# A change to a kernel

A Trainium2 kernel in raw Bass. Each change is traced through the code before it is run; then its result is given, and at the end why.

## The inputs

The reference program's inputs, by name, type and shape:

~~~text
x: float32 [32, 32, 256]
cond_2048: float32 [32, 256]
L0_cond_W_ih: float32 [256, 768]
L0_cond_W_hh: float32 [256, 768]
L0_cond_b_ih: float32 [768]
L0_cond_b_hh: float32 [768]
L0_ffn_w_router: float32 [256, 128]
L0_ffn_w_gate: float32 [256, 1024]
L0_ffn_w_up: float32 [256, 1024]
L0_ffn_w_down: float32 [128, 256]
L0_ffn_amplitudes: float32 [128, 8, 2]
L0_ffn_expert_scale: float32 [128]
L0_ffn_shared_w_gate: float32 [256, 256]
L0_ffn_shared_w_up: float32 [256, 256]
L0_ffn_shared_w_down: float32 [256, 256]
~~~

## The kernel

This version passes the check below.

~~~python
from contextlib import ExitStack
import concourse.bass as bass
from concourse import mybir
F32 = mybir.dt.float32
F32R = mybir.dt.float32r
BF16 = mybir.dt.bfloat16
ALU = mybir.AluOpType
ACT = mybir.ActivationFunctionType
B, T, D = 32, 32, 256
P = 128
Q = 32
NJ = P // Q
FJ = D // NJ
KB = D // P
TC = P // B
NC = T // TC
E, K, I = 128, 8, 128
TOPK, EPS = 4, 1e-8
UW = 256
NU = K * I // UW + 1
NB = 3
LOWEST, HIGHEST = -3.0e38, 3.0e38
HN, R, Z, IN = 0, FJ, 2 * FJ, 3 * FJ
WARM = 13
SKEW = 2
EARLY = [2, 3, 4, 5, 6, 7, 8, 11, 12, 15, 16, 19, 20, 23, 24, 27, 28, 31]
EARLY_SHARES = [[0, 1], [2, 3, 4], [5, 6, 7], [8, 9, 10], [11, 12, 13], [14, 15, 16, 17]]
EARLY_BANK = [0, 1, 2, 0, 1, 2, 0, 3, 4]
KEEP_EARLY = {0: [0], 1: [1], 2: [2], 3: [3, 4], 4: [5], 5: [6], 11: [7], 12: [8]}
X_PARTS = [(0, 4), (4, 8), (8, 16), (16, 24), (24, 32)]
TURN_X = {1: 2, 2: 3, 4: 4}
HI_AT = [(0, 0), (0, 0), (0, 2), (2, 4), (4, 6), (6, 8), (8, 10)]
LO_VECTOR_AT = [[], [], [], [(2, 0)], [(2, 1)], [(4, 0), (4, 1)], [(5, 0), (5, 1)]]
LO_POOL_AT = [[], [], [0], [1], [3], [6], [7], [8], [9]]
NE = len(EARLY)
def build(nc, x, cond, w_ih, w_hh, b_ih, b_hh, w_router, w_gate, w_up, w_down, amplitudes, expert_scale,
          sw_gate, sw_up, sw_down, out):
    with ExitStack() as ctx:
        def sb(name, shape, dt=F32):
            return ctx.enter_context(nc.sbuf_tensor(name, shape, dt))
        def bank(name):
            return ctx.enter_context(nc.psum_tensor(name, [P, 512], F32))
        def sem(name):
            return ctx.enter_context(nc.semaphore(name))
        whh = sb("whh", [P, KB, 3 * D])
        wih = sb("wih", [P, KB, 3 * D])
        wraw = sb("wraw", [P, KB, 2, UW * NU])
        whi = sb("whi", [P, KB, 2, UW * NU], F32R)
        wlo = sb("wlo", [P, KB, 2, UW * NU], F32R)
        rraw = sb("rraw", [P, KB, E])
        wrouter = sb("wrouter", [P, KB, 2, E], F32R)
        draw = sb("draw", [P, 3, D])
        dhi_w = sb("dhi_w", [P, 3, D], F32R)
        dlo_w = sb("dlo_w", [P, 3, D], F32R)
        bi4 = sb("bi4", [NJ, 3, FJ])
        bh4 = sb("bh4", [NJ, 3, FJ])
        bsum = sb("bsum", [NJ, 4 * FJ])
        bias = sb("bias", [P, 4 * FJ])
        early = sb("early", [P, NE, 4 * FJ])
        empty = sb("empty", [P, 2 * P], BF16)
        pick4 = sb("pick4", [NJ, NJ, Q])
        ident = sb("ident", [P, P])
        amp = sb("amp", [P, K, 2])
        amp2 = sb("amp2", [P, K, 2])
        pk = sb("pk", [P, K])
        psum_k = sb("psum_k", [P, 1])
        prec = sb("prec", [P, 1])
        scale_e = sb("scale_e", [P, 1])
        mix = sb("mix", [P, K])
        xj = sb("xj", [P, T, FJ])
        xT = sb("xT", [P, KB, T * B])
        xtok = sb("xtok", [P, NC, D])
        h0 = sb("h0", [P, FJ])
        hT0 = sb("hT0", [P, FJ])
        hT = sb("hT", [P, 2, KB, TC, B])
        hThi = sb("hThi", [P, 3, KB, B, TC], F32R)
        hTlo = sb("hTlo", [P, 3, KB, B, TC], F32R)
        hhalf = sb("hhalf", [P, FJ])
        trz = sb("trz", [P, 2 * FJ])
        m = sb("m", [P, FJ])
        pre = sb("pre", [P, FJ])
        sc_mul = sb("sc_mul", [P, FJ, 2])
        sc_add = sb("sc_add", [P, FJ, 2])
        sc_out = sb("sc_out", [P, FJ, 2])
        th = sb("th", [P, 2, UW])
        p1 = sb("p1", [P, 2, UW])
        q = sb("q", [P, 2, K * I])
        shared = sb("shared", [P, 2, 2 * I])
        lx = sb("lx", [P, E + TOPK])
        v8 = sb("v8", [P, 8])
        keys = sb("keys", [P, 8])
        negmax = sb("negmax", [P, 1])
        ex = sb("ex", [P, E])
        exsum = sb("exsum", [P, 1])
        marked = sb("marked", [P, E + TOPK])
        em = sb("em", [P, E])
        sum4 = sb("sum4", [P, 1])
        den = sb("den", [P, 1])
        rec = sb("rec", [P, 1])
        emT = sb("emT", [P, P])
        coef = sb("coef", [P, 2, K])
        qc = sb("qc", [P, K * I])
        half = sb("half", [P, 4 * I])
        quarter = sb("quarter", [P, 2 * I])
        mixed = sb("mixed", [P, I])
        dhi = sb("dhi", [P, 2, 3, P], F32R)
        dlo = sb("dlo", [P, 2, 3, P], F32R)
        ot = sb("ot", [P, 2, D])
        gates = [bank("gates0"), bank("gates1")]
        unit_bank = [bank(f"unit{n}") for n in range(NB)]
        route = bank("route")
        turned = bank("turned")
        down = bank("down")
        LOGITS, EMT, COEF = slice(0, 2 * E), slice(2 * E, 3 * E), slice(3 * E, 3 * E + K)
        last_turned, last_down = gates[1], gates[0]
        first_z_bank = unit_bank[1]
        early_bank = unit_bank + [turned, down]
        scaled_up = qc[:, 0:2 * UW].rearrange("p (n c) -> p n c", n=2)
        ld_bias = sem("ld_bias")
        ld_wih = [sem(f"ld_wih{s}") for s in range(KB)]
        ld_whh = sem("ld_whh")
        ld_z = sem("ld_z")
        ld_h0 = sem("ld_h0")
        ld_x_first = sem("ld_x_first")
        ld_xj = [None, None] + [sem(f"ld_xj{n}") for n in range(2, len(X_PARTS))]
        ld_x = [sem(f"ld_x{pair}") for pair in range(NC // 2)]
        ld_amp = sem("ld_amp")
        ld_scale = sem("ld_scale")
        ld_routed = [sem(f"ld_routed{pair}") for pair in range(2)]
        ld_shared = sem("ld_shared")
        ld_router = sem("ld_router")
        ld_down = sem("ld_down")
        zeroed = sem("zeroed")
        const_ready = sem("const_ready")
        omz_ready = sem("omz_ready")
        empty_ready = sem("empty_ready")
        lx_ready = sem("lx_ready")
        tail_mix = sem("tail_mix")
        bias_step = sem("bias_step")
        mix_step = sem("mix_step")
        x_raised = sem("x_raised")
        x_turned = sem("x_turned")
        bias_raised = sem("bias_raised")
        bias_ready = sem("bias_ready")
        early_raised = sem("early_raised")
        early_ready = sem("early_ready")
        early_hn = sem("early_hn")
        gates_loaded = sem("gates_loaded")
        w_hi = sem("w_hi")
        w_lo = sem("w_lo")
        w_lo_pool = sem("w_lo_pool")
        gates_ready = sem("gates_ready")
        first_z = sem("first_z")
        first_r = sem("first_r")
        rz_ready = sem("rz_ready")
        m_ready = sem("m_ready")
        pre_ready = sem("pre_ready")
        n_ready = sem("n_ready")
        blend_ready = sem("blend_ready")
        h_ready = sem("h_ready")
        hT_ready = sem("hT_ready")
        hhalf_ready = sem("hhalf_ready")
        hThi_ready = sem("hThi_ready")
        hTlo_ready = sem("hTlo_ready")
        logits_ready = sem("logits_ready")
        unit_ready = sem("unit_ready")
        th_ready = sem("th_ready")
        p1_ready = sem("p1_ready")
        q_ready = sem("q_ready")
        max_ready = sem("max_ready")
        keys_ready = sem("keys_ready")
        den_ready = sem("den_ready")
        rec_ready = sem("rec_ready")
        topk_step = sem("topk_step")
        ex_ready = sem("ex_ready")
        emT_turned = sem("emT_turned")
        emT_ready = sem("emT_ready")
        coef_psum = sem("coef_psum")
        coef_ready = sem("coef_ready")
        pool_mix = sem("pool_mix")
        turned_ready = sem("turned_ready")
        up_scaled = sem("up_scaled")
        dhi_ready = sem("dhi_ready")
        dlo_ready = sem("dlo_ready")
        dlo_last = sem("dlo_last")
        down_ready = sem("down_ready")
        out_ready = sem("out_ready")
        stored = [sem("stored0"), sem("stored1")]
        TOPK_STEPS = 2
        MIX_STEPS = 5
        PIECES = [(u, s) for u in range(NU) for s in range(KB)]
        LO_VECTOR = sum(LO_VECTOR_AT, [])
        LO_POOL = sum(LO_POOL_AT, [])
        LAST = NC - 1
        block = ctx.enter_context(nc.Block())
        def pairs(w):
            return w.rearrange("(p s) n -> p s n", s=KB)
        def natural(tile, columns):
            return tile[:, columns].rearrange("p (c s) -> p c s", s=KB)
        def by_block(tile, a):
            return tile[:, :, a].rearrange("p (s c) -> p c s", s=KB)
        def unit_order(p):
            return list(range(NU)) if p < NC - 1 else [NU - 1] + list(range(NU - 1))
        def load_xj(queue, n, blocks=range(NJ)):
            t0, t1 = X_PARTS[n]
            for j in blocks:
                queue.dma_start(xj[Q * j:Q * (j + 1), t0:t1, :], x[:, t0:t1, FJ * j:FJ * (j + 1)]).then_inc(ld_xj[n], 16)
        def load_wih(queue, s):
            queue.dma_start(wih[:, s, :].rearrange("p (g c) -> p g c", g=3)[:, 0:3:2, :],
                            pairs(w_ih)[:, s, :].rearrange("p (g c) -> p g c", g=3)[:, 0:3:2, :]).then_inc(ld_wih[s], 16)
        def load_x(queue, c0, c1):
            for c in range(c0, c1):
                queue.dma_start(xtok[:, c, :], x.rearrange("b (c t) d -> b c t d", t=TC)[:, c]).then_inc(ld_x[c // 2] if c else ld_x_first, 16)
        def x_block(t, s):
            return xT[:, s, B * t:B * (t + 1)]
        @block.sync
        def _(sp):
            load_x(sp, 0, 1)
            load_wih(sp, 1)
            sp.dma_start(whh[:, :, 0:D], pairs(w_hh)[:, :, 2 * D:3 * D]).then_inc(ld_whh, 16)
            sp.dma_start(whh[:, :, D:2 * D], pairs(w_hh)[:, :, 0:D]).then_inc(ld_whh, 16)
            sp.dma_start(wih[:, :, D:2 * D], pairs(w_ih)[:, :, D:2 * D]).then_inc(ld_z, 16)
            sp.dma_start(whh[:, :, 2 * D:3 * D], pairs(w_hh)[:, :, D:2 * D]).then_inc(ld_z, 16)
            load_x(sp, 1, 2)
            sp.wait_ge(ld_wih[1], 16)
            def load_routed(pair, a, w):
                cols = slice(2 * UW * pair, 2 * UW * (pair + 1))
                sp.dma_start(wraw[:, :, a, cols], pairs(w)[:, :, cols]).then_inc(ld_routed[pair], 16)
            load_routed(0, 0, w_gate)
            load_xj(sp, 2)
            sp.dma_start(rraw[:, :, :], pairs(w_router)).then_inc(ld_router, 16)
            load_routed(0, 1, w_up)
            load_xj(sp, 3)
            load_xj(sp, 4)
            load_routed(1, 0, w_gate)
            load_routed(1, 1, w_up)
            sp.wait_ge(hT_ready, 5)
            for a, w in enumerate((sw_gate, sw_up)):
                sp.dma_start(wraw[:, :, a, K * I:K * I + 2 * I], pairs(w))\
                    .then_inc(ld_shared, 16)
            sp.dma_start(draw[:, 0, :], w_down).then_inc(ld_down, 16)
            sp.dma_start(draw[:, 1:3, :], sw_down.rearrange("(s p) n -> p s n", p=P)).then_inc(ld_down, 16)
            for c in range(2, NC):
                sp.wait_ge(hT_ready, c + 6)
                load_x(sp, c, c + 1)
            def store(p):
                sp.wait_ge(out_ready, p + 1)
                sp.dma_start(out.rearrange("b (c t) d -> c b t d", t=TC)[p], ot[:, p % 2, :])\
                    .then_inc(stored[p % 2], 16)
            for p in range(NC):
                store(p)
            for parity in range(2):
                sp.wait_ge(stored[parity], 16 * (NC // 2))
        @block.gpsimd
        def _(pool):
            pool.wait_ge(zeroed, 2)
            pool.affine_select(out=pick4[:, :, :], in_=pick4[:, :, :], compare_op=ALU.not_equal, fill=1.0,
                               base=0, pattern=[[-1, NJ], [0, Q]], channel_multiplier=1).then_inc(const_ready, 1)
            pool.affine_select(out=ident[:, :], in_=ident[:, :], compare_op=ALU.not_equal, fill=1.0,
                               base=0, pattern=[[-1, P]], channel_multiplier=1).then_inc(const_ready, 1)
            pool.dma_start(amp[:, :, :], amplitudes).then_inc(ld_amp, 16)
            pool.dma_start(scale_e[:, :], expert_scale.rearrange("(e o) -> e o", o=1)).then_inc(ld_scale, 16)
            pool.wait_ge(bias_ready, 1)
            pool.tensor_copy(early[:, :, HN:HN + FJ],
                             bias[:, HN:HN + FJ].rearrange("p (o c) -> p o c", o=1).to_broadcast([P, NE, FJ]))\
                .then_inc(early_hn, 1)
            def halves(t):
                c, k = t // TC, t % TC
                pool.wait_ge(hT_ready, t + 2)
                if k == 0 and c >= 3:
                    pool.wait_ge(unit_ready, NU * (c - 2))
                pool.tensor_copy(hThi[:, c % 3, :, :, k], hT[:, c % 2, :, k, :]).then_inc(hThi_ready, 1)
                pool.wait_ge(hThi_ready, t + 1)
                pool.tensor_tensor(hTlo[:, c % 3, :, :, k], hT[:, c % 2, :, k, :],
                                   hThi[:, c % 3, :, :, k].bitcast(F32), ALU.subtract).then_inc(hTlo_ready, 1)
            def scale_basis(p, part):
                if part == 0:
                    pool.wait_ge(coef_ready, p + 1)
                pool.wait_ge(q_ready, NU * p + 2 * (part + 1))
                ks, cols = slice(K // 2 * part, K // 2 * (part + 1)), slice(K // 2 * I * part, K // 2 * I * (part + 1))
                pool.tensor_tensor(qc[:, cols].rearrange("p (k i) -> p k i", i=I),
                                   q[:, p % 2, cols].rearrange("p (k i) -> p k i", i=I),
                                   coef[:, p % 2, ks].rearrange("p (k o) -> p k o", o=1).to_broadcast([P, K // 2, I]),
                                   ALU.mult).then_inc(pool_mix, 1)
            def add_half(p):
                pool.wait_ge(pool_mix, MIX_STEPS * p + 2)
                pool.tensor_tensor(half[:, :], qc[:, 0:4 * I], qc[:, 4 * I:8 * I], ALU.add).then_inc(pool_mix, 1)
            def add_rest(p):
                pool.wait_ge(pool_mix, MIX_STEPS * p + 3)
                pool.tensor_tensor(quarter[:, :], half[:, 0:2 * I], half[:, 2 * I:4 * I], ALU.add)\
                    .then_inc(pool_mix, 1)
                pool.wait_ge(pool_mix, MIX_STEPS * p + 4)
                if p >= 1:
                    pool.wait_ge(turned_ready, p)
                pool.tensor_tensor(mixed[:, :], quarter[:, 0:I], quarter[:, I:2 * I], ALU.add)\
                    .then_inc(pool_mix, 1)
            def lo_piece(i):
                u, s = PIECES[i]
                cols = slice(UW * u, UW * (u + 1))
                pool.wait_ge(w_hi, i + 2)
                for a in range(2):
                    last = pool.tensor_tensor(wlo[:, s, a, cols], wraw[:, s, a, cols], whi[:, s, a, cols].bitcast(F32),
                                              ALU.subtract)
                last.then_inc(w_lo_pool, 1)
            def lo_down(a):
                pool.wait_ge(w_hi, len(PIECES) + 2)
                pool.tensor_tensor(dlo_w[:, a, :], draw[:, a, :], dhi_w[:, a, :].bitcast(F32), ALU.subtract)\
                    .then_inc(w_lo_pool, 1)
            def mixing(f):
                p, k = f // TC, f % TC
                if p >= 0 and k == 3:
                    scale_basis(p, 0)
                if p >= 1 and k == 0:
                    scale_basis(p - 1, 1)
                if p >= 1 and k == 1:
                    add_half(p - 1)
                if p >= 1 and k == 2:
                    add_rest(p - 1)
            for c in range(NC):
                for k in range(TC):
                    t = TC * c + k
                    halves(t)
                    if t < len(LO_POOL_AT):
                        for i in LO_POOL_AT[t]:
                            lo_piece(i)
                    mixing(t - TC - SKEW)
                    if 0 <= t - len(LO_POOL_AT) < 3:
                        lo_down(t - len(LO_POOL_AT))
            for f in range(T - TC - SKEW, TC * LAST):
                mixing(f)
            scale_basis(LAST - 1, 1)
            add_half(LAST - 1)
            add_rest(LAST - 1)
            scaled = q[:, LAST % 2, :]
            pool.wait_ge(q_ready, NU * LAST + 3)
            pool.tensor_tensor(half[:, 0:2 * I], scaled[:, 0:2 * I], scaled[:, 2 * I:4 * I], ALU.add)\
                .then_inc(tail_mix, 1)
            pool.wait_ge(tail_mix, 1)
            pool.wait_ge(q_ready, NU * LAST + 4)
            pool.tensor_tensor(quarter[:, :], half[:, 0:2 * I], scaled[:, 4 * I:6 * I], ALU.add).then_inc(tail_mix, 1)
        @block.scalar
        def _(act):
            act.dma_start(h0[:, :], cond.rearrange("b (j c) -> j b c", j=NJ)).then_inc(ld_h0, 16)
            load_wih(act, 0)
            for name, dst in ((b_ih, bi4), (b_hh, bh4)):
                act.dma_start(dst[:, :, :], name.rearrange("(g j c) -> j g c", g=3, j=NJ)).then_inc(ld_bias, 16)
            def keep_bias():
                act.wait_ge(bias_raised, 1)
                act.activation(bias[:, :], down[:, 0:4 * FJ], ACT.Copy).then_inc(bias_ready, 1)
            def load_gates(t):
                if t == 2:
                    act.wait_ge(bias_ready, 1)
                if t == EARLY[0]:
                    act.wait_ge(early_hn, 1)
                if t in EARLY:
                    act.wait_ge(early_ready, EARLY.index(t) // 2 + 1)
                act.activation(gates[t % 2][:, 0:4 * FJ], early[:, EARLY.index(t), :] if t in EARLY else bias[:, :],
                               ACT.Copy).then_inc(gates_loaded, 1)
            def tanh_rz(t):
                act.wait_ge(gates_ready, t + 1)
                if t == 0:
                    act.activation(trz[:, 0:FJ], gates[0][:, R:R + FJ], ACT.Tanh, scale=0.5).then_inc(first_r, 1)
                    tanh_n(0)
                    act.wait_ge(first_z, 1)
                    act.activation(trz[:, FJ:2 * FJ], first_z_bank[:, 0:FJ], ACT.Tanh, scale=0.5).then_inc(rz_ready, 1)
                else:
                    act.activation(trz[:, :], gates[t % 2][:, R:R + 2 * FJ], ACT.Tanh, scale=0.5).then_inc(rz_ready, 1)
                act.wait_ge(rz_ready, t + 1)
                act.activation(by_block(sc_mul, 1), natural(trz, slice(FJ, 2 * FJ)), ACT.Copy, bias=0.5, scale=-0.5)\
                    .then_inc(omz_ready, 1)
            def tanh_n(t):
                act.wait_ge(pre_ready, t + 1)
                act.activation(by_block(sc_add, 0), natural(pre, slice(0, FJ)), ACT.Tanh).then_inc(n_ready, 1)
            def hi_router():
                act.wait_ge(ld_router, 16)
                act.activation(wrouter[:, :, 0, :], rraw[:, :, :], ACT.Copy).then_inc(w_hi, 1)
            def hi_pieces(first, end):
                for u, s in PIECES[first:end]:
                    cols = slice(UW * u, UW * (u + 1))
                    act.wait_ge(ld_routed[u // 2] if u < NU - 1 else ld_shared, 16 * 2)
                    act.activation(whi[:, s, :, cols], wraw[:, s, :, cols], ACT.Copy).then_inc(w_hi, 1)
            def hi_down():
                act.wait_ge(ld_down, 32)
                act.activation(dhi_w[:, :, :], draw[:, :, :], ACT.Copy).then_inc(w_hi, 1)
            def tanh_gate(n):
                act.wait_ge(unit_ready, n + 1)
                if n >= 2:
                    act.wait_ge(p1_ready, n - 1)
                act.activation(th[:, n % 2, :], unit_bank[n % NB][:, 0:UW], ACT.Tanh, scale=0.5)\
                    .then_inc(th_ready, 1)
            def topk_keys(p):
                act.wait_ge(max_ready, p + 1)
                act.activation(negmax[:, :], v8[:, 0:1], ACT.Copy, scale=-1.0).then_inc(keys_ready, 1)
                act.activation(keys[:, 0:TOPK], v8[:, 0:TOPK], ACT.Copy).then_inc(keys_ready, 1)
            def topk_den(p):
                act.wait_ge(topk_step, TOPK_STEPS * p + 2)
                act.activation(den[:, :], exsum[:, :], ACT.Identity, bias=sum4[:, :], scale=EPS).then_inc(den_ready, 1)
            def softmax_exp(p):
                act.wait_ge(keys_ready, 2 * p + 2)
                act.activation(ex[:, :], lx[:, 0:E], ACT.Exp, bias=negmax[:, :], accum_out=exsum[:, :])\
                    .then_inc(ex_ready, 1)
            def copy_emT(p):
                act.wait_ge(emT_turned, p + 1)
                act.activation(emT[:, :], route[:, EMT], ACT.Copy).then_inc(emT_ready, 1)
            def scale_up(u):
                n = NU * LAST + 1 + u
                act.wait_ge(unit_ready, n + 1)
                if u == 0:
                    act.wait_ge(coef_ready, NC)
                    act.wait_ge(pool_mix, MIX_STEPS * (LAST - 1) + 3)
                if u >= 2:
                    act.wait_ge(q_ready, n - 1)
                for k in range(2):
                    last = act.activation(scaled_up[:, u % 2, I * k:I * (k + 1)],
                                          unit_bank[n % NB][:, UW + I * k:UW + I * (k + 1)], ACT.Copy,
                                          scale=coef[:, LAST % 2, 2 * u + k:2 * u + k + 1])
                last.then_inc(up_scaled, 1)
            def hi_turned(p, source, parts, step):
                act.wait_ge(turned_ready, step)
                if p >= 2:
                    act.wait_ge(down_ready, p - 1)
                act.activation(dhi[:, p % 2, parts, :], source[:, 0:3 * P].rearrange("p (a b) -> p a b", a=3)[:, parts],
                               ACT.Copy).then_inc(dhi_ready, 1)
            def prepare(t):
                if t + 2 < T:
                    load_gates(t + 2)
                if t == 1:
                    hi_router()
                if t < len(HI_AT):
                    hi_pieces(*HI_AT[t])
                if t == len(HI_AT):
                    hi_down()
            def slot(f):
                p, k = f // TC, f % TC
                if p < 0:
                    return
                if k == 0:
                    if p >= 1:
                        tanh_gate(NU * p - 1)
                    topk_keys(p)
                elif k == 1:
                    softmax_exp(p)
                    tanh_gate(NU * p)
                    topk_den(p)
                elif k == 2:
                    tanh_gate(NU * p + 1)
                    copy_emT(p)
                elif k == 3:
                    tanh_gate(NU * p + 2)
                    tanh_gate(NU * p + 3)
                    if p >= 1:
                        hi_turned(p - 1, turned, slice(0, 3), p)
            keep_bias()
            for c in range(NC):
                for k in range(TC):
                    t = TC * c + k
                    tanh_rz(t)
                    if t > 0:
                        tanh_n(t)
                    prepare(t)
                    slot(t - TC - SKEW)
            for f in range(T - TC - SKEW, TC * LAST):
                slot(f)
            tanh_gate(NU * LAST - 1)
            topk_keys(LAST)
            softmax_exp(LAST)
            tanh_gate(NU * LAST)
            topk_den(LAST)
            copy_emT(LAST)
            for u in range(NU - 1):
                scale_up(u)
                tanh_gate(NU * LAST + 1 + u)
                if u == 0:
                    hi_turned(LAST, last_turned, slice(1, 3), LAST)
                if u == 1:
                    hi_turned(LAST - 1, turned, slice(0, 3), LAST + 1)
            hi_turned(LAST, last_turned, slice(0, 1), LAST + 2)
        @block.tensor
        def _(pe):
            def spread_bias(dst, fresh):
                for j in range(NJ):
                    last = pe.matmul(dst[Q * j:Q * (j + 1), 0:4 * FJ], pick4[:, j, :], bsum[:, :],
                                     start=fresh, stop=True, skip_group_check=True)
                return last
            def turn_x(c, dst):
                pe.wait_ge((ld_x_first, ld_x[0])[c], 16)
                for s in range(KB):
                    last = pe.transpose(dst[:, P * s:P * (s + 1)],
                                        xtok[:, c, :].rearrange("p (f s) -> p s f", s=KB)[:, s, :], ident[:, :])
                last.then_inc(x_raised, 1)
            def wait_x(t):
                pe.wait_ge(x_turned, 1 + [a <= t < b for a, b in X_PARTS].index(True))
            def x_part(t, blocks=range(KB), groups=slice(0, 3)):
                g = gates[t % 2]
                if t < 2 or t % TC == 0 or t - 1 in EARLY:
                    wait_x(t)
                if t >= 2:
                    pe.wait_ge(gates_loaded, t - 1)
                for s in blocks:
                    if t == 0 and groups == slice(0, 3, 2):
                        pe.wait_ge(ld_wih[s], 16)
                    for j in range(NJ):
                        pe.matmul(g[Q * j:Q * (j + 1), R:4 * FJ].rearrange("p (g c) -> p g c", g=3)[:, groups], x_block(t, s),
                                  wih[:, s, :].rearrange("p (g j c) -> p j g c", g=3, j=NJ)[:, j, groups],
                                  start=False, stop=False, skip_group_check=True)
            def early_share(i):
                n, a, t = i // 2, i % 2, EARLY[i]
                dst = early_bank[EARLY_BANK[n]]
                if i == 0:
                    pe.wait_ge(bias_ready, 1)
                if a == 0 and EARLY_BANK[n] in EARLY_BANK[:n]:
                    pe.wait_ge(early_ready, 1 + max(m for m in range(n) if EARLY_BANK[m] == EARLY_BANK[n]))
                wait_x(t)
                for s in range(KB):
                    for j in range(NJ):
                        last = pe.matmul(dst[Q * j:Q * (j + 1), 4 * FJ * a + R:4 * FJ * (a + 1)], x_block(t, s),
                                         wih[:, s, :].rearrange("p (g j c) -> p j g c", g=3, j=NJ)[:, j],
                                         start=(s == 0), stop=(s == KB - 1), skip_group_check=True)
                if a == 1:
                    last.then_inc(early_raised, 1)
            def h_part(t):
                pe.wait_ge(hT_ready, t + 1)
                if t in EARLY:
                    pe.wait_ge(gates_loaded, t - 1)
                g = gates[t % 2]
                for s in range(KB):
                    for j in range(NJ):
                        st = hT[:, (t - 1) // TC % 2, s, (t - 1) % TC, :]
                        last = pe.matmul(g[Q * j:Q * (j + 1), HN:HN + 3 * FJ], st,
                                         whh[:, s, :].rearrange("p (g j c) -> p j g c", g=3, j=NJ)[:, j],
                                         start=False, stop=(s == KB - 1), skip_group_check=True)
                last.then_inc(gates_ready, 1)
            def h_part_rn():
                pe.wait_ge(hT_ready, 1)
                pe.wait_ge(ld_whh, 32)
                for s in range(KB):
                    for j in range(NJ):
                        last = pe.matmul(gates[0][Q * j:Q * (j + 1), HN:HN + 2 * FJ], hT0[:, B * s:B * (s + 1)],
                                         whh[:, s, :].rearrange("p (g j c) -> p j g c", g=3, j=NJ)[:, j, 0:2],
                                         start=False, stop=(s == KB - 1), skip_group_check=True)
                return last
            def z_part():
                for j in range(NJ):
                    pe.matmul(first_z_bank[Q * j:Q * (j + 1), 0:FJ], pick4[:, j, :], bsum[:, Z:Z + FJ],
                              start=True, stop=False, skip_group_check=True)
                for s in range(KB):
                    for j in range(NJ):
                        pe.matmul(first_z_bank[Q * j:Q * (j + 1), 0:FJ], x_block(0, s),
                                  wih[:, s, :].rearrange("p (g j c) -> p j g c", g=3, j=NJ)[:, j, 1],
                                  start=False, stop=False, skip_group_check=True)
                for s in range(KB):
                    for j in range(NJ):
                        last = pe.matmul(first_z_bank[Q * j:Q * (j + 1), 0:FJ], hT0[:, B * s:B * (s + 1)],
                                         whh[:, s, :].rearrange("p (g j c) -> p j g c", g=3, j=NJ)[:, j, 2],
                                         start=False, stop=(s == KB - 1), skip_group_check=True)
                return last
            def wait_low(u, s):
                i = PIECES.index((u, s))
                if (i, 1) in LO_VECTOR:
                    pe.wait_ge(w_lo, LO_VECTOR.index((i, 1)) + 2)
                else:
                    pe.wait_ge(w_lo_pool, LO_POOL.index(i) + 1)
            def three(dst, p, u, blocks):
                cols = slice(UW * u, UW * (u + 1))
                for s in blocks:
                    if p == 0:
                        pe.wait_ge(w_hi, PIECES.index((u, s)) + 2)
                    for n, (st, w) in enumerate(((hThi, whi), (hTlo, whi), (hThi, wlo))):
                        if p == 0 and n == 2:
                            wait_low(u, s)
                        last = pe.matmul(dst, st[:, p % 3, s, :, :].rearrange("p b t -> p (b t)"), w[:, s, :, cols],
                                         start=(s == 0 and n == 0), stop=(s == KB - 1 and n == 2))
                return last
            def logits(p):
                pe.wait_ge(hThi_ready, TC * (p + 1))
                if p == 0:
                    pe.wait_ge(w_lo, 1)
                else:
                    pe.wait_ge(coef_ready, p)
                for s in range(KB):
                    pe.matmul(route[:, LOGITS], hThi[:, p % 3, s, :, :].rearrange("p b t -> p (b t)"),
                              wrouter[:, s, :, :].rearrange("p a e -> p (a e)"),
                              start=(s == 0), stop=False, skip_group_check=True)
                pe.wait_ge(hTlo_ready, TC * (p + 1))
                for s in range(KB):
                    last = pe.matmul(route[:, 0:E], hTlo[:, p % 3, s, :, :].rearrange("p b t -> p (b t)"),
                                     wrouter[:, s, 0, :], start=False, stop=(s == KB - 1), skip_group_check=True)
                last.then_inc(logits_ready, 1)
            def unit(n, blocks):
                p = n // NU
                u = unit_order(p)[n % NU]
                if 0 in blocks:
                    if n >= NB:
                        pe.wait_ge(q_ready, n - NB + 1)
                    else:
                        pe.wait_ge(early_ready, 1 + max(i for i in range(NE // 2) if EARLY_BANK[i] == n))
                last = three(unit_bank[n % NB][:, :].rearrange("p (g n) -> p g n", g=2), p, u, blocks)
                if KB - 1 in blocks:
                    last.then_inc(unit_ready, 1)
            def turn_em(p):
                pe.wait_ge(topk_step, TOPK_STEPS * p + 2)
                pe.transpose(route[:, EMT], em[:, :], ident[:, :]).then_inc(emT_turned, 1)
            def coefficients(p):
                if p == 0:
                    pe.wait_ge(mix_step, 6)
                pe.wait_ge(emT_ready, p + 1)
                pe.matmul(route[:, COEF], emT[:, :], mix[:, :], start=True, stop=True).then_inc(coef_psum, 1)
            def turn_hidden(p):
                pe.wait_ge(q_ready, NU * (p + 1))
                pe.wait_ge(pool_mix, MIX_STEPS * (p + 1))
                if p >= 1:
                    pe.wait_ge(dlo_ready, p)
                else:
                    pe.wait_ge(early_ready, NE // 2)
                pe.transpose(turned[:, 0:P], mixed[:, :], ident[:, :])
                pe.transpose(turned[:, P:2 * P], shared[:, p % 2, 0:P], ident[:, :])
                pe.transpose(turned[:, 2 * P:3 * P], shared[:, p % 2, P:2 * P], ident[:, :]).then_inc(turned_ready, 1)
            def project(p):
                if p == 0:
                    pe.wait_ge(w_lo_pool, len(LO_POOL) + 3)
                pe.wait_ge(dlo_ready, p + 1)
                if p >= 1:
                    pe.wait_ge(out_ready, p)
                for a in range(3):
                    for n, (st, w) in enumerate(((dhi, dhi_w), (dhi, dlo_w), (dlo, dhi_w))):
                        last = pe.matmul(down[:, 0:D], st[:, p % 2, a, :], w[:, a, :],
                                         start=(a == 0 and n == 0), stop=(a == 2 and n == 2))
                last.then_inc(down_ready, 1)
            def last_shared_turned():
                pe.wait_ge(q_ready, NU * LAST + 1)
                for a in range(1, 3):
                    last = pe.transpose(last_turned[:, P * a:P * (a + 1)], shared[:, LAST % 2, P * (a - 1):P * a],
                                        ident[:, :])
                last.then_inc(turned_ready, 1)
            def last_shared_projected():
                pe.wait_ge(dlo_last, 1)
                for a in range(1, 3):
                    for n, (st, w) in enumerate(((dhi, dhi_w), (dhi, dlo_w), (dlo, dhi_w))):
                        pe.matmul(last_down[:, 0:D], st[:, LAST % 2, a, :], w[:, a, :],
                                  start=(a == 1 and n == 0), stop=False, skip_group_check=True)
            def last_mixed_turned():
                pe.wait_ge(tail_mix, 2)
                for n, part in enumerate((quarter[:, 0:I], quarter[:, I:2 * I], q[:, LAST % 2, 6 * I:7 * I],
                                          q[:, LAST % 2, 7 * I:8 * I])):
                    if n == 2:
                        pe.wait_ge(q_ready, NU * NC)
                    last = pe.matmul(last_turned[:, 0:P], part, ident[:, :], start=(n == 0), stop=(n == 3))
                last.then_inc(turned_ready, 1)
            def last_mixed_projected():
                pe.wait_ge(dhi_ready, LAST + 2)
                for n, (st, w) in enumerate(((dhi, dhi_w), (dhi, dlo_w), (dlo, dhi_w))):
                    if n == 2:
                        pe.wait_ge(dlo_last, 2)
                    last = pe.matmul(last_down[:, 0:D], st[:, LAST % 2, 0, :], w[:, 0, :],
                                     start=False, stop=(n == 2), skip_group_check=True)
                last.then_inc(down_ready, 1)
            def prepare(t):
                if t < len(EARLY_SHARES):
                    for i in EARLY_SHARES[t]:
                        early_share(i)
                if t == 0:
                    turn_x(1, unit_bank[2])
            def filler(f):
                p, k = f // TC, f % TC
                if p >= 0:
                    if k == 0:
                        logits(p)
                        unit(NU * p, range(KB))
                        unit(NU * p + 1, [0])
                    if k == 1:
                        unit(NU * p + 1, [1])
                        unit(NU * p + 2, range(KB))
                        if p >= 2:
                            project(p - 2)
                    if k == 2:
                        turn_em(p)
                        unit(NU * p + 3, range(KB))
                        coefficients(p)
                    if k == 3:
                        unit(NU * p + 4, range(KB))
                        if p >= 1:
                            turn_hidden(p - 1)
            def keep_warm(count, dst=turned):
                for _ in range(count):
                    pe.matmul(dst[:, 0:2 * P], empty[:, 0:P], empty[:, :], start=True, stop=True, skip_group_check=True)
            pe.wait_ge(empty_ready, 1)
            keep_warm(WARM)
            keep_warm(1, gates[0])
            keep_warm(1, gates[1])
            pe.wait_ge(const_ready, 2)
            turn_x(0, route)
            keep_warm(3)
            x_part(0, [0], slice(0, 3, 2))
            x_part(1, [0], slice(0, 3, 2))
            pe.wait_ge(bias_step, 3)
            spread_bias(down, True).then_inc(bias_raised, 1)
            spread_bias(gates[0], False)
            spread_bias(gates[1], False)
            x_part(0, [1], slice(0, 3, 2))
            x_part(1, [1], slice(0, 3, 2))
            keep_warm(2)
            h_part_rn().then_inc(gates_ready, 1)
            pe.wait_ge(ld_z, 32)
            z_part().then_inc(first_z, 1)
            x_part(1, range(KB), slice(1, 2))
            for c in range(NC):
                for k in range(TC):
                    t = TC * c + k
                    if t > 0:
                        h_part(t)
                    if 1 <= t < T - 1 and t + 1 not in EARLY:
                        x_part(t + 1)
                    prepare(t)
                    filler(t - TC - SKEW)
            for f in range(T - TC - SKEW, TC * LAST):
                filler(f)
            n = NU * LAST
            logits(LAST)
            unit(n, range(KB))
            unit(n + 1, range(KB))
            project(LAST - 2)
            turn_em(LAST)
            unit(n + 2, [0])
            coefficients(LAST)
            last_shared_turned()
            unit(n + 2, [1])
            turn_hidden(LAST - 1)
            unit(n + 3, range(KB))
            unit(n + 4, range(KB))
            last_shared_projected()
            project(LAST - 1)
            last_mixed_turned()
            last_mixed_projected()
        @block.vector
        def _(dve):
            dve.memset(empty[:, :], 0.0).then_inc(empty_ready, 1)
            dve.memset(pick4[:, :, :], 0.0).then_inc(zeroed, 1)
            dve.memset(ident[:, :], 0.0).then_inc(zeroed, 1)
            dve.memset(sc_mul[:, :, :], 0.0).then_inc(zeroed, 1)
            dve.memset(lx[:, E:E + TOPK], LOWEST).then_inc(zeroed, 1)
            dve.memset(keys[:, TOPK:8], LOWEST).then_inc(zeroed, 1)
            dve.wait_ge(zeroed, 5)
            def keep_x(c):
                dve.wait_ge(x_raised, c + 1)
                dve.tensor_copy(xT[:, :, TC * B * c:TC * B * (c + 1)].rearrange("p s (t b) -> p s t b", t=TC),
                                (route, unit_bank[2])[c][:, 0:2 * P].rearrange("p (s b t) -> p s t b", s=KB, t=TC))\
                    .then_inc(x_turned, 1)
            dve.wait_ge(ld_h0, 16)
            dve.transpose(hT0[:, :].rearrange("p (s b) -> p s b", s=KB), h0[:, :].rearrange("p (c s) -> p s c", s=KB)).then_inc(hT_ready, 1)
            dve.tensor_scalar(hhalf[:, :], h0[:, :], 0.5, None, ALU.mult).then_inc(hhalf_ready, 1)
            keep_x(0)
            def turn_x(n):
                t0, t1 = X_PARTS[n]
                dve.wait_ge(ld_xj[n], 16 * NJ)
                dve.transpose(xT[:, :, B * t0:B * t1], xj[:, t0:t1, :].rearrange("p t (c s) -> p s (t c)", s=KB))\
                    .then_inc(x_turned, 1)
            dve.wait_ge(ld_bias, 32)
            dve.tensor_copy(bsum[:, HN:HN + FJ], bh4[:, 2, :]).then_inc(bias_step, 1)
            dve.tensor_tensor(bsum[:, R:R + 2 * FJ].rearrange("j (g c) -> j g c", g=2),
                              bi4[:, 0:2, :], bh4[:, 0:2, :], ALU.add).then_inc(bias_step, 1)
            dve.tensor_copy(bsum[:, IN:IN + FJ], bi4[:, 2, :]).then_inc(bias_step, 1)
            dve.wait_ge(bias_step, 3)
            def keep_early(n):
                dve.wait_ge(early_raised, n + 1)
                if n == 0:
                    dve.wait_ge(bias_ready, 1)
                dve.tensor_tensor(early[:, 2 * n:2 * n + 2, R:4 * FJ],
                                  early_bank[EARLY_BANK[n]][:, :].rearrange("p (a c) -> p a c", a=2)[:, :, R:4 * FJ],
                                  bias[:, R:4 * FJ].rearrange("p (o c) -> p o c", o=1).to_broadcast([P, 2, 3 * FJ]),
                                  ALU.add).then_inc(early_ready, 1)
            def gru_step(t):
                c, k = t // TC, t % TC
                g = gates[t % 2]
                if t == 0:
                    dve.wait_ge(first_r, 1)
                else:
                    dve.wait_ge(rz_ready, t + 1)
                dve.scalar_tensor_tensor(out=m[:, :], in0=trz[:, 0:FJ], scalar=1.0, in1=g[:, HN:HN + FJ],
                                         op0=ALU.add, op1=ALU.mult).then_inc(m_ready, 1)
                dve.wait_ge(m_ready, t + 1)
                dve.scalar_tensor_tensor(out=pre[:, :], in0=m[:, :], scalar=0.5, in1=g[:, IN:IN + FJ],
                                         op0=ALU.mult, op1=ALU.add).then_inc(pre_ready, 1)
                dve.wait_ge(hhalf_ready, t + 1)
                if t == 0:
                    dve.wait_ge(rz_ready, 1)
                dve.scalar_tensor_tensor(out=by_block(sc_add, 1), in0=natural(trz, slice(FJ, 2 * FJ)), scalar=1.0,
                                         in1=natural(hhalf, slice(0, FJ)),
                                         op0=ALU.add, op1=ALU.mult).then_inc(blend_ready, 1)
                dve.wait_ge(blend_ready, t + 1)
                dve.wait_ge(n_ready, t + 1)
                if t == 0:
                    dve.wait_ge(omz_ready, 1)
                dve.tensor_tensor_scan(sc_out[:, :, :].rearrange("p f a -> p (f a)"),
                                       sc_mul[:, :, :].rearrange("p f a -> p (f a)"),
                                       sc_add[:, :, :].rearrange("p f a -> p (f a)"),
                                       0.0, ALU.mult, ALU.add).then_inc(h_ready, 1)
                dve.wait_ge(h_ready, t + 1)
                if k == 0 and c >= 2:
                    dve.wait_ge(hTlo_ready, TC * (c - 1))
                dve.transpose(hT[:, c % 2, :, k, :], sc_out[:, :, 1]).then_inc(hT_ready, 1)
                dve.tensor_scalar(natural(hhalf, slice(0, FJ)), by_block(sc_out, 1), 0.5, None, ALU.mult).then_inc(hhalf_ready, 1)
            def lo_router():
                dve.wait_ge(w_hi, 1)
                dve.tensor_tensor(wrouter[:, :, 1, :], rraw[:, :, :],
                                  wrouter[:, :, 0, :].bitcast(F32), ALU.subtract).then_inc(w_lo, 1)
            def lo_half(i, a):
                u, s = PIECES[i]
                cols = slice(UW * u, UW * (u + 1))
                dve.wait_ge(w_hi, i + 2)
                dve.tensor_tensor(wlo[:, s, a, cols], wraw[:, s, a, cols], whi[:, s, a, cols].bitcast(F32),
                                  ALU.subtract).then_inc(w_lo, 1)
            def mixing_table(step):
                if step == 0:
                    dve.wait_ge(ld_amp, 16)
                else:
                    dve.wait_ge(mix_step, step)
                if step == 0:
                    dve.tensor_tensor(amp2[:, :, :], amp[:, :, :], amp[:, :, :], ALU.mult).then_inc(mix_step, 1)
                elif step == 1:
                    dve.tensor_tensor(pk[:, :], amp2[:, :, 0], amp2[:, :, 1], ALU.add).then_inc(mix_step, 1)
                elif step == 2:
                    dve.tensor_reduce(psum_k[:, :], pk[:, :], mybir.AxisListType.X, ALU.add).then_inc(mix_step, 1)
                elif step == 3:
                    dve.tensor_scalar(prec[:, :], psum_k[:, :], EPS, None, ALU.add).then_inc(mix_step, 1)
                elif step == 4:
                    dve.reciprocal(prec[:, :], prec[:, :]).then_inc(mix_step, 1)
                else:
                    dve.wait_ge(ld_scale, 16)
                    dve.tensor_scalar(mix[:, :], pk[:, :], prec[:, :], scale_e[:, :], ALU.mult, ALU.mult)\
                        .then_inc(mix_step, 1)
            def gated_p1(n):
                dve.wait_ge(th_ready, n + 1)
                if n >= 2:
                    dve.wait_ge(q_ready, n - 1)
                dve.scalar_tensor_tensor(out=p1[:, n % 2, :], in0=th[:, n % 2, :], scalar=1.0,
                                         in1=unit_bank[n % NB][:, 0:UW], op0=ALU.add, op1=ALU.mult)\
                    .then_inc(p1_ready, 1)
            def gated_q(n):
                p = n // NU
                u = unit_order(p)[n % NU]
                dve.wait_ge(p1_ready, n + 1)
                if n % NU == 0 and p >= 2:
                    dve.wait_ge(pool_mix, MIX_STEPS * (p - 2) + 2)
                dst = q[:, p % 2, UW * u:UW * (u + 1)] if u < NU - 1 else shared[:, p % 2, :]
                dve.scalar_tensor_tensor(out=dst, in0=p1[:, n % 2, :], scalar=0.5, in1=unit_bank[n % NB][:, UW:2 * UW],
                                         op0=ALU.mult, op1=ALU.mult).then_inc(q_ready, 1)
            def scaled_q(u):
                n = NU * LAST + 1 + u
                dve.wait_ge(p1_ready, n + 1)
                dve.wait_ge(up_scaled, u + 1)
                dve.tensor_tensor(q[:, LAST % 2, UW * u:UW * (u + 1)], p1[:, n % 2, :], scaled_up[:, u % 2, :],
                                  ALU.mult).then_inc(q_ready, 1)
            def copy_logits(p):
                dve.wait_ge(logits_ready, p + 1)
                dve.tensor_reduce(lx[:, 0:E], route[:, LOGITS].rearrange("p (a e) -> p e a", a=2), mybir.AxisListType.X,
                                  ALU.add).then_inc(lx_ready, 1)
            def topk_max(p):
                dve.wait_ge(lx_ready, p + 1)
                dve.max(v8[:, :], lx[:, 0:E]).then_inc(max_ready, 1)
            def topk_mark(p):
                dve.wait_ge(keys_ready, 2 * p + 2)
                dve.match_replace(out=marked[:, :], in_to_replace=keys[:, :], in_values=lx[:, :],
                                  imm_value=HIGHEST).then_inc(topk_step, 1)
            def topk_em(p):
                dve.wait_ge(topk_step, TOPK_STEPS * p + 1)
                dve.wait_ge(ex_ready, p + 1)
                dve.scalar_tensor_tensor(out=em[:, :], in0=marked[:, 0:E], scalar=HIGHEST, in1=ex[:, :],
                                         op0=ALU.is_equal, op1=ALU.mult, accum_out=sum4[:, :]).then_inc(topk_step, 1)
            def scale_coefficients(p):
                dve.wait_ge(den_ready, p + 1)
                dve.reciprocal(rec[:, :], den[:, :]).then_inc(rec_ready, 1)
                dve.wait_ge(rec_ready, p + 1)
                dve.wait_ge(coef_psum, p + 1)
                dve.tensor_scalar(coef[:, p % 2, :], route[:, COEF], rec[:, :], 0.5 if p == LAST else 1.0,
                                  ALU.mult, ALU.mult).then_inc(coef_ready, 1)
            def lo_turned(p, source, parts, step):
                dve.wait_ge(dhi_ready, step)
                dve.tensor_tensor(dlo[:, p % 2, parts, :],
                                  source[:, 0:3 * P].rearrange("p (a b) -> p a b", a=3)[:, parts],
                                  dhi[:, p % 2, parts, :].bitcast(F32), ALU.subtract)\
                    .then_inc(dlo_ready if p < LAST else dlo_last, 1)
            def residual(p, source):
                dve.wait_ge(down_ready, p + 1)
                if p >= 2:
                    dve.wait_ge(ld_x[p // 2], 32)
                else:
                    dve.wait_ge(ld_x_first if p == 0 else ld_x[0], 16)
                if p >= 2:
                    dve.wait_ge(stored[p % 2], 16 * (p // 2))
                dve.tensor_tensor(ot[:, p % 2, :], source[:, 0:D], xtok[:, p, :], ALU.add).then_inc(out_ready, 1)
            def prepare(t):
                if t in TURN_X:
                    turn_x(TURN_X[t])
                for n in KEEP_EARLY.get(t, []):
                    keep_early(n)
                if t == 0:
                    keep_x(1)
                if t == 1:
                    mixing_table(5)
                if t == 1:
                    lo_router()
                if t < len(LO_VECTOR_AT):
                    for i, a in LO_VECTOR_AT[t]:
                        lo_half(i, a)
            def slot(f):
                p, k = f // TC, f % TC
                if p < 0:
                    return
                if k == 0:
                    copy_logits(p)
                    topk_max(p)
                    if p >= 1:
                        gated_p1(NU * p - 1)
                    topk_mark(p)
                    if p >= 1:
                        gated_q(NU * p - 1)
                    if p >= 2:
                        lo_turned(p - 2, turned, slice(0, 3), p - 1)
                elif k == 1:
                    topk_em(p)
                    gated_p1(NU * p)
                    gated_q(NU * p)
                elif k == 2:
                    gated_p1(NU * p + 1)
                    gated_q(NU * p + 1)
                    scale_coefficients(p)
                    if p >= 2:
                        residual(p - 2, down)
                elif k == 3:
                    gated_p1(NU * p + 2)
                    gated_p1(NU * p + 3)
                    gated_q(NU * p + 2)
                    gated_q(NU * p + 3)
            for step in range(5):
                mixing_table(step)
            for c in range(NC):
                for k in range(TC):
                    gru_step(TC * c + k)
                    prepare(TC * c + k)
                    slot(TC * c + k - TC - SKEW)
            for f in range(T - TC - SKEW, TC * LAST):
                slot(f)
            n = NU * LAST
            copy_logits(LAST)
            topk_max(LAST)
            gated_p1(n - 1)
            topk_mark(LAST)
            gated_q(n - 1)
            lo_turned(LAST - 2, turned, slice(0, 3), LAST - 1)
            topk_em(LAST)
            gated_p1(n)
            gated_q(n)
            residual(LAST - 2, down)
            scale_coefficients(LAST)
            for u in range(NU - 1):
                gated_p1(n + 1 + u)
                scaled_q(u)
                if u == 0:
                    lo_turned(LAST, last_turned, slice(1, 3), LAST)
                if u == 1:
                    lo_turned(LAST - 1, turned, slice(0, 3), LAST + 1)
            residual(LAST - 1, down)
            lo_turned(LAST, last_turned, slice(0, 1), LAST + 2)
            residual(LAST, last_down)
_INS = ['x', 'cond_2048', 'L0_cond_W_ih', 'L0_cond_W_hh', 'L0_cond_b_ih', 'L0_cond_b_hh', 'L0_ffn_w_router',
        'L0_ffn_w_gate', 'L0_ffn_w_up', 'L0_ffn_w_down', 'L0_ffn_amplitudes', 'L0_ffn_expert_scale',
        'L0_ffn_shared_w_gate', 'L0_ffn_shared_w_up', 'L0_ffn_shared_w_down']
_OUT = ((B, T, D), 'float32')
def kernel(**inputs):
    import numpy as _np
    import concourse.bacc as _bacc
    from concourse import mybir as _mybir
    from concourse.bass_utils import run_bass_kernel_spmd as _run
    nc = _bacc.Bacc("TRN2", target_bir_lowering=False, num_devices=1)
    arrays, args = {}, []
    for name in _INS:
        a = _np.ascontiguousarray(inputs[name])
        arrays[f"in_{name}_dram"] = a
        args.append(nc.dram_tensor(f"in_{name}_dram", a.shape, _mybir.dt.from_np(a.dtype), kind="ExternalInput").ap())
    shape, dtype = _OUT
    out = nc.dram_tensor("out_0_dram", shape, _mybir.dt.from_np(_np.dtype(dtype)), kind="ExternalOutput").ap()
    build(nc, *args, out)
    r = _run(nc, [arrays], core_ids=[0])
    return r.results[0]["out_0_dram"]
~~~

## The check

Each version is built for the chip and then run in the instruction-level simulator with its race detector on. The run must end, and the outputs must be finite and agree with the reference within bounds. A version can fail by a data race, a semaphore race, a deadlock, NaN or inf, wrong values, a read of memory that it has not written, or a refusal by the build. The simulator fills memory that was never written with NaN and refuses most reads of bytes that still belong to an earlier tile.

## Change 1, to the kernel above

~~~diff
--- before.py
+++ after.py
@@ -24,7 +24,7 @@
 WARM = 13
 SKEW = 2
 EARLY = [2, 3, 4, 5, 6, 7, 8, 11, 12, 15, 16, 19, 20, 23, 24, 27, 28, 31]
-EARLY_SHARES = [[0, 1], [2, 3, 4], [5, 6, 7], [8, 9, 10], [11, 12, 13], [14, 15, 16, 17]]
+EARLY_SHARES = [[1], [2, 3, 4], [5, 6, 7], [8, 9, 10], [11, 12, 13], [14, 15, 16, 17]]
 EARLY_BANK = [0, 1, 2, 0, 1, 2, 0, 3, 4]
 KEEP_EARLY = {0: [0], 1: [1], 2: [2], 3: [3, 4], 4: [5], 5: [6], 11: [7], 12: [8]}
 X_PARTS = [(0, 4), (4, 8), (8, 16), (16, 24), (24, 32)]
@@ -700,6 +700,7 @@
             x_part(1, [1], slice(0, 3, 2))
             keep_warm(2)
             h_part_rn().then_inc(gates_ready, 1)
+            early_share(0)
             pe.wait_ge(ld_z, 32)
             z_part().then_inc(first_z, 1)
             x_part(1, range(KB), slice(1, 2))
~~~

### Trace

1. Hunk by hunk.
   - Hunk 1 changes `EARLY_SHARES[0]` from `[0, 1]` to `[1]`, so PE's `prepare(0)` issues only share 1.
   - Hunk 2 puts `early_share(0)` on PE between `h_part_rn().then_inc(gates_ready, 1)` and `pe.wait_ge(ld_z, 32)`. It touches `unit_bank[0]`, `xT`, `wih`, and the waits on `bias_ready` and `x_turned`.

2. Is the set of shares still complete? The lists now cover 1 to 17, and share 0 is issued by hand before share 1. `early_raised` is incremented only under `if a == 1`, that is by odd i, so it still gets nine increments, the first from share 1. `keep_early(0)` waits for `early_raised` 1, which comes after both shares on PE, whose matmuls complete in program order. The counts hold.

3. Can the moved share hang? For i = 0: n = 0, a = 0, t = 2, dst = `unit_bank[0]`.
   - It waits for `bias_ready` 1, from ACT's `keep_bias()`, which waits for `bias_raised` 1. PE has already issued that at `spread_bias(down, True).then_inc(bias_raised, 1)`.
   - `EARLY_BANK[0]` is not in the empty slice `EARLY_BANK[:0]`, so there is no `early_ready` wait.
   - `wait_x(2)` asks `x_turned` >= 1 (part (0, 4)), given by `keep_x(0)` on DVE, whose own needs are `x_raised` 1 and the load of h0.

   None of these depends on anything later on PE, so there is no cycle.

4. Is the PSUM bank free? The share writes columns 64 to 255 of `unit_bank[0]` on four 32-partition quadrants, with `start=(s == 0)`. Before this, PE wrote `turned`, `gates`, `route` and `down`; `z_part` uses `unit_bank[1]` and `turn_x(1, ...)` uses `unit_bank[2]`. Share 1 later starts its groups in columns 320 to 511 of the same bank. Its clear removes bits but leaves share 0's data, as the Trainium skill's PSUM page states, and share 0 is finished by then. No clash here.

5. Are the moving operands present? The matmul reads `wih[:, s, :].rearrange("p (g j c) -> p j g c", g=3, j=NJ)[:, j]`. With D = 256, FJ = 64 and j = 0, that is columns 0 to 63, 256 to 319 and 512 to 575; over j = 0..3 it covers all 768 columns. Who writes each part?
   - `load_wih` selects `[:, 0:3:2, :]`, groups 0 and 2: columns 0 to 255 and 512 to 767, signalled on `ld_wih[s]`. PE waited for both in `x_part(0, [0], ...)` and `x_part(0, [1], ...)`.
   - Group 1, columns 256 to 511, comes from `sp.dma_start(wih[:, :, D:2 * D], ...).then_inc(ld_z, 16)`.

6. Does an earlier wait imply that second load? PE's waits before the moved call are `empty_ready`, `const_ready`, `ld_x_first`, `x_turned`, `ld_wih`, `bias_step`, `hT_ready`, `ld_whh` 32, and then the share's own two. `ld_whh` counts the two whh loads queued before the z load on SP, and completion of those says nothing about a later DMA. `bias_ready` descends from the bias loads and PE. `x_turned` descends from the `xtok` load. No producer in these chains waits on `ld_z`. The only `ld_z` wait in the kernel is PE's `pe.wait_ge(ld_z, 32)`, now after the share. In the earlier placement, `prepare(0)` came after it.

7. So for s = 0, j = 0, PE reads `wih[:, 0, 256:320]` while SP's DMA writes those bytes with nothing between them. The z load is 128 × 2 × 256 × 4 = 262144 bytes, and it follows two whh loads of equal size. The PE can arrive as soon as whh lands. The DMA may land before, during or after the read. If late, the memory holds the NaN fill.

8. Other neighbours: `z_part` and `x_part(1, ..., slice(1, 2))`, which read the same group, stay behind the `ld_z` wait. `load_gates(2)` still waits for `early_ready` 1. Nothing further is disturbed.

9. Weighing: the one fault is the unordered pair of the z-column DMA write and the share's matmul read. It is unordered on every schedule, whereas the NaN or never-written read depends on the arrival time. With the race detector on, the forecast is a data race on `wih`.

Verdict before the run: it fails with a data race (chance of passing: 3 in 100).

### Result

The version failed with a data race.

~~~text
RaceCondition: Single-core race (core 0)
READ(wih) without proper synchronization with prior op WRITE(wih) that updates ld_z to 16, but this READ only waited on ld_z >= 0. The prior op is SDMA packets on HWDGE queue of SP (qSPDynamicHW) engines 0,1,2,3,4,5,6,7,8,9,10,11,12,13,14,15 (#4 on engine 0).
Prior Instruction I-56 :  SP DMACopy out=[dt.float32@wih_set+256:[[1536, 128], [768, 2], [1, 256]]] in=[dt.float32@in_L0_cond_W_ih_dram_set+256:[[768, 256], [1, 1], [1, 256]]] queue=qSPDynamicHW mode=Copy oob_is_err=True cce_op=AluOpType.bypass single_packet=False ant_dge_precooked=False  update:S[ld_z]+=16
Current Instruction I-954 :  PE Matmult wait:S[x_turned]>=1 out=[dt.float32@unit0_set+64:[[512, 32], [1, 192]]] in=[dt.float32@wih_set:[[1536, 128], [256, 3], [1, 64]], dt.float32@xT_set+64:[[2048, 128], [1, 32]]] start_tensor_calc=True stop_tensor_calc=False tile_size=(128, 32) tile_position=(0, 0) 
~~~

## Trying a fix

Steps 5 and 6 found this fault. I-954 is share 0's first matmul, reading `wih` before PE waits on `ld_z`; I-56 is the SP load of group 1. The repair must put `pe.wait_ge(ld_z, 32)` before the share, which stays ahead of `z_part()`.

~~~diff
--- before.py
+++ after.py
@@ -701,6 +701,6 @@
             keep_warm(2)
             h_part_rn().then_inc(gates_ready, 1)
+            pe.wait_ge(ld_z, 32)
             early_share(0)
-            pe.wait_ge(ld_z, 32)
             z_part().then_inc(first_z, 1)
             x_part(1, range(KB), slice(1, 2))
~~~

The count of 32 covers both loads on `ld_z`, so all 768 columns of `wih` have landed before the share reads them. The SP loads behind that wait depend on nothing from PE, so no new cycle arises. Share 0 still precedes share 1, and `early_raised` keeps its nine increments. `z_part()` uses another bank. The remaining risk is a hidden second fault in `unit_bank[0]`, which nothing else touches this early. Chance of passing: 96 in 100.

The patched version passed the check.

The run confirms that the race is gone and that the share's new place hides no second fault in the simulator; the patched version was not run on a chip. The patch cures the fault and keeps share 0 ahead of `z_part()`. It gives up the overlap with the wait for `ld_z`: groups 0 and 2 of the share now wait too, though only group 1 needs it. Splitting the share by group is another possible place to mend.

## Why change 1 failed

A read that spans several loads needs each load's own completion. The Trainium skill's DMA page says that data has surely landed only at the full semaphore count, and that completion is not FIFO per issuing engine. Before the change, `prepare(0)` issued share 0 behind the wait on PE's queue. On a chip a late load would give the share stale weights for t = 2; not run on a chip.

The trace in hindsight. Steps 5 to 7 decided it, and the unordered pair they found holds. The z load's size in step 7 recounts correctly, and `pe.wait_ge(ld_z, 32)` is the kernel's sole wait on `ld_z`. The failing run settles that the detector reports the unordered pair as a race rather than as a read of unwritten memory; the patched version's pass agrees that the order was what was missing.

To carry over. When an instruction is moved ahead of a semaphore wait, list every DMA that fills any part of its operands: a weight tile loaded in column groups under different semaphores needs each group's load known complete, by the reading engine's own wait or one that reaches it through other semaphores, before a read that spans them.
